# A change to a kernel

A Trainium2 kernel in raw Bass. Each change is traced through the code before it is run; then its result is given, and at the end why.

## The inputs

From the reference program:

~~~python
kernel_name = 'mk_recurrent_d1_jaxref_r4_53a5fc'
~~~

The reference program's inputs, by name, type and shape:

~~~text
L0_attn_x: float32 [1, 2048, 512]
L0_attn_Wq: float32 [512, 2048]
L0_attn_Wk: float32 [512, 2048]
L0_attn_Wv: float32 [512, 2048]
L0_attn_Wz: float32 [512, 2048]
L0_attn_Wa: float32 [512, 16]
L0_attn_Wb: float32 [512, 16]
L0_attn_conv_q_w: float32 [2048, 4]
L0_attn_conv_k_w: float32 [2048, 4]
L0_attn_conv_v_w: float32 [2048, 4]
L0_attn_norm_w: float32 [2048]
L0_attn_Wout: float32 [2048, 512]
L0_ffn_up_weight: float32 [2048, 512]
L0_ffn_down_weight: float32 [512, 2048]
L0_ffn_up_scale: float32 [2048]
L0_ffn_down_scale: float32 [512]
L0_ffn_output_scale: float32 [1]
~~~

## The kernel

This version passes the check below. Parts that the changes do not touch are left out, as marked.

~~~python
import concourse.bass as bass
from concourse import mybir
from contextlib import ExitStack
def gated_recurrent_block_kernel(
    nc: bass.Bass,
    x: bass.AP,
    wq: bass.AP,
    wk: bass.AP,
    wv: bass.AP,
    wz: bass.AP,
    wa: bass.AP,
    wb: bass.AP,
# ... lines 13 to 22 left out
    masks: bass.AP,
# ... lines 24 to 26 left out
):
# ... lines 28 to 31 left out
    P = 128
    S, HID = x.shape
    KT = HID // P
    HD = wq.shape[1]
    D = P
    H = HD // D
# ... lines 38 to 40 left out
    G = S // CH
    BC = CH // P
    NB = S // P
    LAGS = 4
    HALO = LAGS - 1
    TAPS = 4
    BW = P + LAGS
    AB = 2 * H
    LN_EPS, RMS_EPS, NORM_FLOOR = 1e-5, 1e-6, 1e-24
    SCALE = float(D) ** -0.5
    C_ID, C_SEL, C_HALO, C_BAND, C_PER = 0, P, 2 * P, 3 * P, 3 * P + BW
    o_scratch = nc.dram_tensor("o_scratch", [HD, S], fp32).ap()
    def wait(eng, sem, count):
        if isinstance(count, int) and count <= 0:
            return
        eng.wait_ge(sem, count)
    top = ExitStack()
    with top:
        def sb(name, shape, dt=fp32, at=top):
            return at.enter_context(nc.sbuf_tensor(name, shape, dt))
        def sem(name, at=top):
            return at.enter_context(nc.semaphore(name))
        const = sb("const", [P, masks.shape[1]])
        neg_half = sb("neg_half", [P, 2 * NB])
        x_hi = sb("x_hi", [P, KT, S], f32r)
        x_lo = sb("x_lo", [P, KT, S], f32r)
# ... lines 67 to 73 left out
        up_raw = sb("up_raw", [P, 2, KT, WG * P])
# ... lines 75 to 85 left out
        def sum_squares(bank, blocks):
            for b in blocks:
                last = nc.tensor.matmul(bank[:, 2 * b:2 * b + 2], sq_sum[:, b * P:(b + 1) * P],
                                        ones[:, :], start=True, stop=True)
            return last
        ident = const[:, C_ID:C_ID + P]
        sel_own = const[:, C_SEL:C_SEL + P]
        sel_next = const[:, C_HALO:C_HALO + P]
        band = const[:, C_BAND:C_BAND + BW]
        period = const[:, C_PER:C_PER + LAGS]
        banks = [top.enter_context(nc.psum_tensor(f"bank{i}", [P, 512], fp32)) for i in range(4)]
# ... lines 97 to 99 left out
        with att:
            cw = {n: sb(f"cw_{n}", [P, H * TAPS], at=att) for n in "qkv"}
            gate0 = sb("gate0", [P, NB, H * LAGS], at=att)
            raw = {n: sb(f"raw_{n}", [P, KT, D], at=att) for n in "qkvz"}
            w_hi = {n: sb(f"whi_{n}", [P, KT, D], f32r, at=att) for n in "qkvz"}
            w_lo = {n: sb(f"wlo_{n}", [P, KT, D], f32r, at=att) for n in "qkvz"}
# ... lines 106 to 113 left out
def attention(nc, env):
    (fp32, f32r, ALU, ACT, P, S, HID, KT, H, D, CH, G, BC, NB, LAGS, HALO, TAPS, BW, AB, SCALE, LN_EPS,
     NORM_FLOOR, sb, sem, wait) = (
        env[n] for n in ("fp32", "f32r", "ALU", "ACT", "P", "S", "HID", "KT", "H", "D", "CH", "G", "BC", "NB",
                         "LAGS", "HALO", "TAPS", "BW", "AB", "SCALE", "LN_EPS", "NORM_FLOOR", "sb", "sem",
                         "wait"))
    (const, neg_half, x_hi, x_lo, sq_sum, ident, sel_own, sel_next, band, period, banks, pair, banks2, cw, gate0,
     raw, w_hi, w_lo, raw_in, whi_done, wlo_done, w_slice, nw_sb, us_sb, o_scratch, up_raw, down_raw, ones,
     ones_set, o_stored) = (
        env[n] for n in ("const", "neg_half", "x_hi", "x_lo", "sq_sum", "ident", "sel_own", "sel_next", "band",
                         "period", "banks", "pair", "banks2", "cw", "gate0", "raw", "w_hi", "w_lo", "raw_in",
                         "whi_done", "wlo_done", "w_slice", "nw_sb", "us_sb", "o_scratch", "up_raw",
                         "down_raw", "ones", "ones_set", "o_stored"))
    sum_squares, SQ_EARLY = env["sum_squares"], env["SQ_EARLY"]
    NC = H * G
    HALF = D // 2
    with ExitStack() as ctx:
# ... lines 131 to 135 left out
        rot = {"q": sb("rot_q", [P, S + LAGS], at=ctx), "k": sb("rot_k", [P, S], at=ctx)}
        norms = sb("norms", [P, 2, 2 * BC], at=ctx)
        rnorm = sb("rnorm", [P, 2, 2 * BC], at=ctx)
        rq_x = sb("rq_x", [P, BC, LAGS], at=ctx)
        rq_parts = sb("rq_parts", [P, (NB + 1), 2, LAGS], f32r, at=ctx)
        sel_r = sb("sel_r", [P, 2, P], f32r, at=ctx)
        gate_k = sb("gate_k", [P, G, BC, LAGS], at=ctx)
        gates = sb("gates", [P, BC, LAGS], at=ctx)
        coef = sb("coef", [P, 2, BC, BW], at=ctx)
        v_tok = sb("v_tok", [P, NB, D], at=ctx)
# ... lines 146 to 149 left out
        bank_tqv, bank_tk = banks[2], banks[3]
# ... lines 151 to 156 left out
        xt = [home.rearrange("p (b d) -> p b d", b=BC) for home in homes]
        spare = flat(coef[:, :, :, :], 4)
        stats = spare[:, 0:6 * NB].rearrange("p (b n) -> p b n", b=NB)
        mean_var = spare[:, 6 * NB:8 * NB].rearrange("p (b n) -> p b n", b=NB)
        rstd = spare[:, 8 * NB:9 * NB]
        ab_raw, ab_hi, ab_lo = raw["z"], w_hi["z"], w_lo["z"]
        ab_t = rot["q"][0:AB, 0:S]
        ab = out_sq[:, :].rearrange("p (b n) -> p b n", b=NB)
        bx = flat(v_tok[:, :, :], 3)[:, 0:(NB + 1) * H * LAGS].rearrange(
            "p (b h r) -> p b h r", b=NB + 1, h=H)
        ab_banks = (pair[:, 0:CH], pair[:, CH:2 * CH], banks2[0][:, :], banks2[1][:, :])
# ... lines 168 to 174 stand in the diff
        ab_in = sem("ab_in", ctx)
        stats_done = sem("stats_done", ctx)
        moments = sem("moments", ctx)
        var_eps = sem("var_eps", ctx)
        rstd_done = sem("rstd_done", ctx)
        normed = sem("normed", ctx)
        turned_x = sem("turned_x", ctx)
        hi_done = sem("hi_done", ctx)
        lo_done = sem("lo_done", ctx)
        abw_hi = sem("abw_hi", ctx)
        abw_lo = sem("abw_lo", ctx)
# ... lines 186 to 190 left out
        picked = sem("picked", ctx)
        prod_done = sem("prod_done", ctx)
# ... lines 193 to 199 left out
        conv_done = {n: sem(f"conv_done_{n}", ctx) for n in "qkv"}
# ... lines 201 to 203 left out
        turned_v = sem("turned_v", ctx)
        norms_done = sem("norms_done", ctx)
# ... lines 206 to 224 left out
        def back(h, g, k):
            h2, g2 = (h, g - k) if g >= k else (h - 1, g - k + G)
            if isinstance(h2, int) and not 0 <= h2 < H:
                return None
            return h2, g2
# ... lines 230 to 236 left out
            for g in range(G):
                step(H - 1, g)
            for g in range(3):
                step(H, g)
        def is_start(h, g):
            return isinstance(h, int) and h == 0 and g == 0
        def is_last(h):
            return isinstance(h, int) and h >= H - 1
        def cols(g):
            return slice(g * CH, (g + 1) * CH)
# ... lines 247 to 256 stand in the diff
            sp.dma_start(ab_raw[:, :, H:AB], env["wb"].rearrange("(t p) n -> p t n", p=P)).then_inc(ab_in, 16)
            load_x(2)
            load_x(3)
            for n in "qkv":
                sp.dma_start(raw[n][:, :, :], w_slice(n, 0)).then_inc(raw_in[n], 16)
            for n in "qkv":
                sp.dma_start(cw[n][:, :], env[f"conv_{n}"]).then_inc(small_in, 16)
            sp.dma_start(nw_sb[:, :], env["norm_w"]).then_inc(small_in, 16)
            sp.dma_start(us_sb[:, :], env["up_scale"]).then_inc(small_in, 16)
            sp.dma_start(cos[:, :], env["rope_cos"]).then_inc(tables_in, 16)
            sp.dma_start(sin[:, :], env["rope_sin"]).then_inc(tables_in, 16)
            wait(sp, abw_lo, 1)
# ... lines 269 to 273 left out
            def step(h, g):
# ... lines 275 to 281 left out
                if not (isinstance(h, int) and h >= H):
                    for n in "qk":
                        wait(sp, conv_done[n], 3 * c + 3)
                        wait(sp, rope_done[n], 3 * (c - 1))
                        for to, frm in ((0, HALF), (HALF, 0)):
                            sp.dma_start(swapped[n][to:to + HALF, g % 2, :], y[n][frm:frm + HALF, g % 2, :]
                                         ).then_inc(swap_in[n][g % 2], 16)
                if at := back(h, g, 3):
                    h3, g3 = at
                    wait(sp, o_done, c - 2)
                    sp.dma_start(o_scratch[bass.ds(h3 * D, D), cols(g3)], o_buf[:, g3 % 2, :]
                                 ).then_inc(o_stored[g3 % 2], 16)
            for i in range(2):
                env["load_ffn_weights"](sp, i)
# ... lines 296 to 318 stand in the diff
                                        ALU.subtract).then_inc(wlo_done[n], 1)
            for n in "qkvz":
                split_lo(n, 0)
            pool.wait_ge(const_in, 16)
            pool.wait_ge(gate_done, 2)
            def step(h, g):
                c = h * G + g
                if at := back(h, g, 1):
                    h1, g1 = at
                    blocks = slice(g1 * BC, (g1 + 1) * BC)
                    wait(pool, floor_done, c)
                    nc.gpsimd.tensor_tensor(rnorm[:, g1 % 2, :], norms[:, g1 % 2, :],
                                            neg_half[:, 0:2 * BC], ALU.pow).then_inc(root_done, 1)
                    wait(pool, root_done, c)
                    wait(pool, rq_done, c - 1)
                    spread = (rnorm[:, g1 % 2, 0:BC][:, :, None].broadcast_to([P, BC, LAGS]),
                              period[:, None, :].broadcast_to([P, BC, LAGS]))
                    nc.gpsimd.tensor_tensor(rq_x[:, :, :], *spread, ALU.mult).then_inc(rq_spread, 1)
                    wait(pool, rq_picked, c - 3)
                    nc.gpsimd.tensor_tensor(rq_parts[:, blocks, 0, :], *spread, ALU.mult).then_inc(rq_spread, 1)
                    wait(pool, rq_spread, 2 * c)
                    nc.gpsimd.tensor_tensor(rq_parts[:, blocks, 1, :], rq_x[:, :, :],
                                            rq_parts[:, blocks, 0, :].bitcast(fp32), ALU.subtract
                                            ).then_inc(rq_done, 1)
                    wait(pool, gates_done, c - 3)
                    nc.gpsimd.tensor_tensor(
                        gate_k[:, g1, :, :], gate0[:, blocks, bass.ds(h1 * LAGS, LAGS)],
                        rnorm[:, g1 % 2, BC:2 * BC][:, :, None].broadcast_to([P, BC, LAGS]),
                        ALU.mult).then_inc(rnorm_done, 1)
                if g == 1 and back(h, g, 0) and not (isinstance(h, int) and h == 0):
# ... lines 349 to 354 left out
        def _(act):
            act.wait_ge(const_in, 16)
            nc.scalar.activation(sel_r[:, :, :].rearrange("p a n -> p (a n)"), const[:, P:3 * P], ACT.Copy
                                 ).then_inc(sel_done, 1)
            act.wait_ge(ab_in, 32)
            nc.scalar.activation(ab_hi[:, :, :], ab_raw[:, :, :], ACT.Copy).then_inc(abw_hi, 1)
            for b in range(NB):
                act.wait_ge(turned_x, b + 1)
                nc.scalar.activation(x_hi[:, :, b * P:(b + 1) * P],
                                     banks[b % 4][:, :].rearrange("p (t n) -> p t n", t=KT),
                                     ACT.Copy).then_inc(hi_done, 1)
                if b >= NB - 3:
                    n = "qkv"[b - NB + 3]
# ... lines 368 to 381 left out
            def silu_and_tap(n, bank, h, g, c):
                wait(act, proj_done[n], c + 1)
                wait(act, conv_done[n], 3 * (c - 1))
                nc.scalar.activation(u[n][:, g % 2, HALO:], bank[:, :], ACT.Silu).then_inc(silu_done[n], 1)
                wait(act, conv_done[n], 3 * c)
                wait(act, silu_done[n], 2 * c + 1)
                if n == "v":
                    wait(act, turned_v, c - 1)
# ... lines 390 to 400 left out
            def step(h, g):
                c = h * G + g
                front = back(h, g, 0)
                if at := back(h, g, 1):
                    g1 = at[1]
                    wait(act, turned_qk, c)
                    wait(act, rnorm_done, c - 2)
                    for i, bank in enumerate((bank_tqv, bank_tk)):
                        for b in range(BC):
                            block_of = bank[:, b * P:(b + 1) * P]
                            last = nc.scalar.activation(block_of, block_of, ACT.Square,
                                                        accum_out=norms[:, g1 % 2, i * BC + b:i * BC + b + 1])
                    last.then_inc(norms_done, 1)
                if front:
                    silu_and_tap("q", bank_qv, h, g, c)
                if front:
                    silu_and_tap("k", bank_kz, h, g, c)
                if at := back(h, g, 1):
                    g1 = at[1]
                    wait(act, turned_v, c)
                    wait(act, out_done, c - 3)
                    nc.scalar.activation(v_tok[:, g1 * BC:(g1 + 1) * BC, :],
                                         bank_tqv[:, :].rearrange("p (b d) -> p b d", b=BC),
# ... lines 424 to 426 left out
                if front:
# ... lines 428 to 431 left out
                if back(h, g, 3):
# ... lines 433 to 435 left out
                if is_start(h, g):
                    for i in range(2):
                        part = gate0[:, i * HALF_NB:(i + 1) * HALF_NB, :]
                        act.wait_ge(prod_done, i + 1)
                        nc.scalar.activation(part, part, ACT.Tanh, scale=0.5).then_inc(tanh_done, 1)
                if at := back(h, g, 2):
                    g2 = at[1]
                    wait(act, proj_done["z"], c - 1)
                    wait(act, o_done, c - 3)
                    nc.scalar.activation(z_act[:, g2 % 2, :], bank_kz[:, :], ACT.Silu).then_inc(z_done, 1)
                if g == 1 and front and not (isinstance(h, int) and h == 0):
                    split_hi("z", h, c - 2)
# ... lines 448 to 482 stand in the diff
            dve.wait_ge(ab_done, 1)
            dve.wait_ge(const_in, 16)
            for r in range(LAGS):
                nc.vector.tensor_scalar(bx[:, 0:NB, :, r], ab[:, :, H:AB], period[:, r:r + 1], None, ALU.mult
                                        ).then_inc(bx_done, 1)
            dve.wait_ge(tables_in, 32)
            def conv_tap(n, i, h, g, c):
                if i == 1:
                    wait(dve, tap_done[n], c + 1)
                else:
                    wait(dve, conv_done[n], 3 * c + i - 1)
                nc.vector.scalar_tensor_tensor(
                    y[n][:, g % 2, :], u[n][:, g % 2, i:i + CH], cw[n][:, bass.ds(h * TAPS + i, 1)],
                    y[n][:, g % 2, :], ALU.mult, ALU.add).then_inc(conv_done[n], 1)
            def rope(n, i, g, c):
                to, sw = rot[n][:, cols(g)], swapped[n][:, g % 2, :]
                if i == 0:
                    wait(dve, conv_done[n], 3 * c + 3)
                    wait(dve, scores_done, c - 3)
                    op = nc.vector.tensor_tensor(to, y[n][:, g % 2, :], cos[:, cols(g)], ALU.mult)
                elif i == 1:
                    wait(dve, swap_in[n][g % 2], 32 * (c // 2 + 1) if isinstance(c, int) else
                         c * 16 + (32 if g % 2 == 0 else 16))
                    op = nc.vector.tensor_tensor(sw, sw, sin[:, cols(g)], ALU.mult)
                else:
                    wait(dve, rope_done[n], 3 * c + 2)
                    op = nc.vector.tensor_tensor(to, to, sw, ALU.add)
                op.then_inc(rope_done[n], 1)
            def step(h, g):
                c = h * G + g
                if at := back(h, g, 1):
                    g1 = at[1]
                    wait(dve, norms_done, c)
                    nc.vector.tensor_scalar(norms[:, g1 % 2, :], norms[:, g1 % 2, :], NORM_FLOOR, None, ALU.max
                                            ).then_inc(floor_done, 1)
                if back(h, g, 0):
# ... lines 519 to 524 stand in the diff
                    rope("k", 0, g, c)
                    conv_tap("v", 3, h, g, c)
                    for i in (1, 2):
# ... lines 528 to 541 stand in the diff
                        nc.vector.tensor_scalar(part, part, 1.0, 0.5 * SCALE, ALU.add, ALU.mult
                                                ).then_inc(gate_done, 1)
                at2, at3 = back(h, g, 2), back(h, g, 3)
                if at2:
                    h2, g2 = at2
                    w = coef[:, g2 % 2, :, :]
                    wait(dve, rq_picked, c - 1)
                    parts = bank_rq[:, 0:2 * BC * LAGS].rearrange("p (b k r) -> p b k r", b=BC, k=2)
                    nc.vector.tensor_reduce(gates[:, :, :], parts.rearrange("p b k r -> p b r k"),
                                            mybir.AxisListType.X, ALU.add).then_inc(rq_joined, 1)
                    wait(dve, rq_joined, c - 1)
                    wait(dve, rnorm_done, c - 1)
                    nc.vector.tensor_tensor(gates[:, :, :], gates[:, :, :], gate_k[:, g2, :, :], ALU.mult
# ... lines 555 to 558 left out
                    nc.vector.tensor_tensor(
                        w.rearrange("p b (a r) -> p b a r", r=LAGS),
                        scores.rearrange("p b (a r) -> p b a r", r=LAGS),
                        gates[:, :, None, :].broadcast_to([P, BC, BW // LAGS, LAGS]),
                        ALU.mult).then_inc(gated, 1)
                if at3:
# ... lines 565 to 569 left out
                    nc.vector.scalar_tensor_tensor(o_buf[:, g3 % 2, :], bank_out[:, :],
                                                   nw_sb[:, bass.ds(h3, 1)], z_act[:, g3 % 2, :],
                                                   ALU.mult, ALU.mult).then_inc(o_done, 1)
                if at2:
                    wait(dve, gated, c - 1)
                    nc.vector.tensor_tensor(w, w, band[:, None, :].broadcast_to([P, BC, BW]), ALU.mult
                                            ).then_inc(coef_done, 1)
                if at3:
                    nc.vector.tensor_tensor(sq_sum[:, cols(g3)], sq_sum[:, cols(g3)], out_sq[:, :], ALU.add
# ... lines 579 to 581 left out
        def _(pe):
            def turn_x(g):
                for b in range(g * BC, (g + 1) * BC):
                    pe.wait_ge(normed, b + 1)
                    wait(pe, lo_done, b - 3)
                    for t in range(KT):
                        last = nc.tensor.transpose(banks[b % 4][:, t * P:(t + 1) * P],
                                                   xt[g][:, b % BC, t * P:(t + 1) * P], ident)
                    last.then_inc(turned_x, 1)
            def project_ab(g):
                pe.wait_ge(lo_done, (g + 1) * BC)
                terms = [(w, part, t) for w, part in ((ab_hi, x_hi), (ab_lo, x_hi), (ab_hi, x_lo))
                         for t in range(KT)]
                for i, (w, part, t) in enumerate(terms):
                    last = nc.tensor.matmul(ab_banks[g], w[:, t, :], part[:, t, cols(g)],
                                            start=(i == 0), stop=(i == len(terms) - 1))
                last.then_inc(ab_proj, 1)
            pe.wait_ge(const_in, 16)
            turn_x(0)
            turn_x(1)
            pe.wait_ge(abw_lo, 1)
            project_ab(0)
            turn_x(2)
            project_ab(1)
            turn_x(3)
            project_ab(2)
            project_ab(3)
            pe.wait_ge(cleared, 6)
            def project(n, bank, h, g, c):
                wait(pe, wlo_done[n], h + 1)
                terms = [(w, part, t) for w, part in ((w_hi, x_hi), (w_lo, x_hi), (w_hi, x_lo))
                         for t in range(KT)]
                for i, (w, part, t) in enumerate(terms):
# ... lines 615 to 620 stand in the diff
                wait(pe, o_done, c - 3)
                if g3 > 0:
                    nc.tensor.matmul(bank_out[:, 0:LAGS], v_tok[:, g3 * BC - 1, :],
                                     coef[:, (g3 - 1) % 2, BC - 1, P:BW], start=True, stop=False,
                                     skip_group_check=True)
                for b in range(BC):
                    width = BW if b < BC - 1 else P
                    last = nc.tensor.matmul(bank_out[:, b * P:b * P + width], v_tok[:, g3 * BC + b, :],
                                            coef[:, g3 % 2, b, 0:width], start=(b == 0 and g3 == 0),
                                            stop=(b == BC - 1), skip_group_check=True)
                last.then_inc(out_done, 1)
            def step(h, g):
                c = h * G + g
                front = back(h, g, 0)
                at1, at2, at3 = (back(h, g, k) for k in (1, 2, 3))
                if at1:
                    g1 = at1[1]
                    wait(pe, v_tok_done, c - 1)
                    wait(pe, norms_done, c - 1)
                    for n, bank in (("q", bank_tqv), ("k", bank_tk)):
                        wait(pe, conv_done[n], 3 * c)
                        for b in range(BC):
                            last = nc.tensor.transpose(bank[:, b * P:(b + 1) * P],
                                                       y[n][:, g1 % 2, b * P:(b + 1) * P], ident)
                    last.then_inc(turned_qk, 1)
                if front:
                    wait(pe, silu_done["v"], 2 * c)
                    project("q", bank_qv, h, g, c)
                if is_start(h, g):
                    pe.wait_ge(abt_done, G)
                    for b in range(NB):
                        last = nc.tensor.transpose(bank_ab[:, b * AB:(b + 1) * AB], ab_t[:, b * P:(b + 1) * P],
                                                   ident[0:AB, 0:AB])
                    last.then_inc(ab_turned, 1)
                if front:
                    wait(pe, z_done, c - 2)
                    project("k", bank_kz, h, g, c)
                if is_start(h, g):
                    pe.wait_ge(bx_done, LAGS + 1)
                    for i in range(2):
                        own = bx[:, i * HALF_NB:(i + 1) * HALF_NB, :, :].rearrange("p b h r -> p (b h r)")
                        after = bx[:, i * HALF_NB + 1:(i + 1) * HALF_NB + 1, :, :].rearrange(
                            "p b h r -> p (b h r)")
# ... lines 664 to 677 stand in the diff
                if at3 and front:
                    sum_values(at3[1], c)
                if at2:
                    if front:
                        wait(pe, silu_done["k"], 2 * c + 2)
# ... lines 683 to 688 stand in the diff
                        pe.wait_ge(sq_added, NC - BC + SQ_EARLY // BC)
                        sum_squares(bank_tk, range(SQ_EARLY))
                    sum_values(at3[1], c)
                if at2:
                    g2 = at2[1]
                    ahead = 1 if g2 < G - 1 else 0
                    wait(pe, rq_done, c - 1 + ahead)
                    wait(pe, gates_done, c - 2)
                    if is_start(h, g - 2):
                        pe.wait_ge(sel_done, 1)
                    own = rq_parts[:, g2 * BC:(g2 + 1) * BC, :, :].rearrange("p b k r -> p (b k r)")
                    after = rq_parts[:, g2 * BC + 1:(g2 + 1) * BC + 1, :, :].rearrange("p b k r -> p (b k r)")
                    nc.tensor.matmul(bank_rq[:, 0:2 * BC * LAGS], sel_r[:, 0, :], own, start=True, stop=False)
                    nc.tensor.matmul(bank_rq[:, 0:2 * BC * LAGS], sel_r[:, 1, :], after, start=False, stop=True
# ... lines 703 to 706 left out
                    for b in range(BC):
                        at = (g2 * BC + b) * P
                        last = nc.tensor.matmul(scores[:, b, :], rot["k"][:, at:at + P], rot["q"][:, at:at + BW],
                                                start=True, stop=True)
                    last.then_inc(scores_done, 1)
            schedule(pe, step)
def ffn_and_output(nc, env):
    (fp32, f32r, ALU, ACT, P, S, HID, KT, H, D, HD, FT, CH, G, BC, NB, RMS_EPS, sb, sem, wait) = (
        env[n] for n in ("fp32", "f32r", "ALU", "ACT", "P", "S", "HID", "KT", "H", "D", "HD", "FT", "CH", "G",
                         "BC", "NB", "RMS_EPS", "sb", "sem", "wait"))
    (neg_half, x_hi, x_lo, sq_sum, us_sb, banks, pair, banks2, o_scratch, WG, up_raw, down_raw, up_in,
     down_in, load_ffn_weights, ones, o_stored) = (
        env[n] for n in ("neg_half", "x_hi", "x_lo", "sq_sum", "us_sb", "banks", "pair", "banks2",
# ... lines 720 to 722 left out
    x_view = env["x"].rearrange("(b p) d -> p b d", p=P)
    out_view = env["out"].rearrange("(b p) d -> p b d", p=P)
    WR = 4
    with ExitStack() as ctx:
        up_sign = sb("up_sign", [P, KT, FT * P], f32r, at=ctx)
# ... lines 728 to 734 left out
        wo_raw = sb("wo_raw", [P, KT, HID], at=ctx)
        o_raw = sb("o_raw", [P, WR, CH], at=ctx)
        mean_sq = sb("mean_sq", [P, NB], at=ctx)
        rms = sb("rms", [P, NB], at=ctx)
        assert H == G * KT and HID == CH
        def wo_tile(part, a, t):
            return part[:, t, bass.ds(a * CH, CH)]
# ... lines 742 to 760 left out
        wo_in = [sem(f"wo_in{i}", ctx) for i in range(KT)]
# ... lines 762 to 776 left out
        def is_first(n):
            return isinstance(n, int) and n == 0
        wout_at = {2 + 3 * t: t for t in range(KT)}
# ... lines 780 to 787 left out
        def _(sp):
            def load_wout(a):
                for t in range(KT):
                    wait(sp, wo_lo_done, (a - 1) * KT + t + 1)
                    sp.dma_start(wo_raw[:, t, :], env["wout"][bass.ds((a * KT + t) * D, D), :]
                                 ).then_inc(wo_in[t], 16)
# ... lines 794 to 796 left out
            def store_g(n):
                wait(sp, g_done, (n + 1) * BC)
                sp.dma_start(g_scratch[:, bass.ds(n * BC, BC), :], g_buf[:, :, :]).then_inc(g_stored, 16)
            def store_y(n):
                for b in range(BC):
                    wait(sp, y_done, n * BC + b + 1)
                    sp.dma_start(out_view[:, bass.ds(n * BC + b, 1), :], y_out[:, b:b + 1, :]
                                 ).then_inc(y_stored, 16)
            def out_chunk(n):
                for h in range(H):
                    if not is_first(n) or h >= WR:
                        wait(sp, o_lo_done, n * H + h - WR + 1)
                        load_o(n, h)
                    if h == H // 2:
                        if is_first(n):
                            wait(sp, up_signed, FT // WG)
                            wait(sp, down_signed, FT // WG)
                            wait(sp, g_stored, 16 * G)
                        else:
                            store_y(n - 1)
                        sp.dma_start(x_res, x_view[:, bass.ds(n * BC, BC), :]).then_inc(x_res_in, 16)
                        sp.dma_start(g_res, g_scratch[:, bass.ds(n * BC, BC), :]).then_inc(g_res_in, 16)
            sp.dma_start(scale_row[:, :], env["down_scale"].partition_broadcast(P)).then_inc(scale_in, 16)
            sp.dma_start(out_scale[:, :], env["output_scale"].partition_broadcast(P)).then_inc(scale_in, 16)
            for i in range(2, FT // WG):
                wait(sp, up_signed, i - 1)
                wait(sp, down_signed, i - 1)
                load_ffn_weights(sp, i)
            load_wout(0)
            for i in range(2):
                sp.wait_ge(o_stored[i], 16 * (H * G) // 2)
            for h in range(WR):
                load_o(0, h)
            with sp.Fori(1, G) as n:
                store_g(n - 1)
                load_wout(n)
            store_g(G - 1)
            out_chunk(0)
            with sp.Fori(1, G) as n:
                out_chunk(n)
            store_y(G - 1)
            sp.wait_ge(y_stored, 16 * NB)
        @block.gpsimd
        def _(pool):
            pool.wait_ge(mean_done, 1)
            nc.gpsimd.tensor_tensor(rms[:, :], mean_sq[:, :], neg_half[:, 0:NB], ALU.pow).then_inc(rms_done, 1)
        @block.scalar
        def _(act):
            def up_signs(i):
                act.wait_ge(up_in[i % 2], 16 * (i // 2 + 1))
# ... lines 847 to 852 left out
            def wout_hi(a, t):
                nc.scalar.activation(wo_tile(x_hi, a, t), wo_raw[:, t, :], ACT.Copy).then_inc(wo_hi_done, 1)
            def hidden(n, j, wout=None):
                i = n * FT + j
                if wout is not None:
                    wait(act, wo_in[wout], 16 * n)
                wait(act, up_done, i + 1)
                wait(act, hid_lo_done, i - 1)
                nc.scalar.activation(relu[:, j % 2, :], up_banks[j % 2][:, :], ACT.Relu,
                                     scale=us_sb[:, j:j + 1]).then_inc(relu_done, 1)
                wait(act, relu_done, i + 1)
                wait(act, down_done, i - 1)
# ... lines 865 to 888 stand in the diff
                more = j % WG == 0 and j // WG + 1 < FT // WG
                if more:
                    up_signs(j // WG + 1)
                hidden(0, j)
                if more:
                    down_signs(j // WG + 1)
            with act.Fori(1, G) as n:
                for j in range(FT):
                    hidden(n, j, wout_at.get(j))
                    if j == 1:
                        silu_g(n - 1)
            out_chunks(act, lambda n, sums, sums_before: out_chunk(n))
        @block.vector
        def _(dve):
            def wout_lo(a, t):
                wait(dve, wo_hi_done, a * KT + t + 1)
                nc.vector.tensor_tensor(wo_tile(x_lo, a, t), wo_raw[:, t, :],
                                        wo_tile(x_hi, a, t).bitcast(fp32), ALU.subtract
                                        ).then_inc(wo_lo_done, 1)
            def split_hidden(n, j):
                i = n * FT + j
                wait(dve, hid_hi_done, i + 1)
                wait(dve, down_done, i - 1)
# ... lines 912 to 921 stand in the diff
                if last:
                    dve.wait_ge(last_done, b + 1)
                elif b == 0:
                    wait(dve, proj_used, (n + 1) * H)
                if b == 0:
                    wait(dve, g_res_in, 16 * (n + 1))
                    wait(dve, x_res_in, 16 * (n + 1))
                    wait(dve, y_stored, 16 * BC * n)
                nc.vector.scalar_tensor_tensor(
                    y_out[:, b, :], sums[b], rms[:, bass.ds(n * BC + b, 1)], g_res[:, b, :],
                    ALU.mult, ALU.mult).then_inc(acc_read, 1)
                wait(dve, acc_read, (G + n) * BC + b + 1)
                nc.vector.tensor_tensor(y_out[:, b, :], y_out[:, b, :], x_res[:, b, :], ALU.add
# ... lines 935 to 942 stand in the diff
                    else:
                        wait(dve, proj_used, n * H + h - 1)
# ... lines 945 to 952 stand in the diff
                        finish(n - 1, h, sums_before)
            dve.wait_ge(scale_in, 32)
            nc.vector.tensor_scalar(scale_row[:, :], scale_row[:, :], out_scale[:, 0:1], None, ALU.mult
                                    ).then_inc(scaled, 1)
            dve.wait_ge(sq_total, 1)
            nc.vector.tensor_scalar(
                mean_sq[:, :], bank_sq[:, 0:2 * NB].rearrange("p (b r) -> p b r", r=2)[:, :, 0],
                1.0 / HD, RMS_EPS, ALU.mult, ALU.add).then_inc(mean_done, 1)
            dve.wait_ge(scaled, 1)
            for j in range(FT):
                split_hidden(0, j)
            with dve.Fori(1, G) as n:
                for j in range(FT):
                    split_hidden(n, j)
                    if j == 0:
                        read_acc(n - 1)
                    if j in wout_at:
                        wout_lo(n - 1, wout_at[j])
            out_chunks(dve, out_chunk)
            for b in range(BC):
                finish(G - 1, b, acc_sets[(G - 1) % 2], last=True)
        @block.tensor
        def _(pe):
            def up(n, j):
                i = n * FT + j
                if is_first(n):
                    wait(pe, up_signed, j // WG + 1)
                wait(pe, relu_done, i - 1)
                for k in range(2 * KT):
                    part, t = (x_hi, x_lo)[k // KT], k % KT
                    last = nc.tensor.matmul(up_banks[j % 2][:, :], up_sign[:, t, j * P:(j + 1) * P],
                                            part[:, t, bass.ds(n * CH, CH)],
                                            start=(k == 0), stop=(k == 2 * KT - 1))
                last.then_inc(up_done, 1)
            def down(n, j):
                if is_first(n):
                    wait(pe, down_signed, j // WG + 1)
                wait(pe, hid_lo_done, n * FT + j + 1)
                for b in range(BC):
                    if j == 0 and is_first(n) and b == 3:
                        pe.wait_ge(mean_done, 1)
                    elif j == 0:
                        wait(pe, acc_read, (n - 1) * BC + b + 1)
                    for part in (hid_hi, hid_lo):
                        last = nc.tensor.matmul(acc[b], part[:, j % 2, b * P:(b + 1) * P],
                                                down_sign[:, j, :], start=(j == 0 and part is hid_hi),
                                                stop=(j == FT - 1 and part is hid_lo))
                last.then_inc(down_done, 1)
            def ffn_chunk(n):
                for j in range(FT):
                    if j + 1 < FT:
                        up(n, j + 1)
                    elif not (isinstance(n, int) and n == G - 1):
                        up(n + 1, 0)
                    down(n, j)
            def project(h, b, sums):
                for k, (part, w) in enumerate(((o_hi, x_hi), (o_lo, x_hi), (o_hi, x_lo))):
                    last = nc.tensor.matmul(sums[b], part[:, h % 2, b * P:(b + 1) * P],
                                            wo_tile(w, h // KT, h % KT),
                                            start=(h == 0 and k == 0), stop=(h == H - 1 and k == 2))
                return last
            def out_chunk(n, sums, sums_before):
                is_final = isinstance(n, int) and n == G - 1
                for h in range(H - 2 if is_final else H):
                    if is_first(n) and (h == 0 or h >= (G - 1) * KT):
                        wait(pe, wo_lo_done, max(h + 1, (G - 1) * KT))
                    wait(pe, o_lo_done, n * H + h + 1)
                    for b in range(BC):
                        if h == 0 and is_first(n) and b >= 2:
                            pe.wait_ge(relu_done, G * FT - 3 + b)
                        elif h == 0 and not is_first(n):
                            wait(pe, acc_read, (G + n - 2) * BC + b + 1)
                        last = project(h, b, sums)
                    last.then_inc(proj_used, 1)
                if is_final:
                    for b, h in ((0, H - 2), (1, H - 2), (0, H - 1), (1, H - 1),
                                 (2, H - 2), (2, H - 1), (3, H - 2), (3, H - 1)):
                        wait(pe, o_lo_done, n * H + h + 1)
                        last = project(h, b, sums)
                        if h == H - 1:
                            last.then_inc(last_done, 1)
            env["sum_squares"](bank_sq, range(env["SQ_EARLY"], NB)).then_inc(sq_total, 1)
# ... lines 1035 to 1040 left out
def shape_constants(seq, head, lags):
# ... lines 1042 to 1044 left out
    after = own + 128
    band = np.arange(128 + lags)[None, :] - p[:, None]
    masks = np.concatenate([
# ... lines 1048 to 1058 left out
    return masks, cos, sin
def kernel(**inputs):
# ... lines 1061 to 1070 left out
    masks, cos, sin = shape_constants(seq, given["Wq"].shape[1] // heads, 4)
    arrays = {
# ... lines 1073 to 1082 left out
        "masks": masks, "rope_cos": cos, "rope_sin": sin,
# ... lines 1084 to 1094 left out
~~~

## The check

Each version is built for the chip and then run in the instruction-level simulator with its race detector on. The run must end, and the outputs must be finite and agree with the reference within bounds. A version can fail by a data race, a semaphore race, a deadlock, NaN or inf, wrong values, a read of memory that it has not written, or a refusal by the build. The simulator fills memory that was never written with NaN and refuses most reads of bytes that still belong to an earlier tile.

## Change 1, to the kernel above

~~~diff
--- before.py
+++ after.py
@@ -168,7 +168,7 @@
         bank_ab, pick_banks = pair[:, 0:CH], (pair[:, CH:2 * CH], banks2[0][:, :])
         HALF_NB = NB // 2
         const_in = sem("const_in", ctx)
-        x_in = [sem(f"x_in{g}", ctx) for g in range(G)]
+        x_in = [sem(f"x_in{i}", ctx) for i in range(BC + G - 1)]
         small_in = sem("small_in", ctx)
         ab_zeroed = sem("ab_zeroed", ctx)
         root_set = sem("root_set", ctx)
@@ -247,10 +247,12 @@
         @block.sync
         def _(sp):
             def load_x(g):
-                sp.dma_start(xt[g], env["x"].rearrange("(b p) d -> p b d", p=P)[:, g * BC:(g + 1) * BC, :]
-                             ).then_inc(x_in[g], 16)
-            load_x(0)
-            sp.dma_start(const[:, :], env["masks"]).then_inc(const_in, 16)
+                sp.dma_start(xt[g], x_view[:, g * BC:(g + 1) * BC, :]).then_inc(x_in[BC + g - 1], 16)
+            x_view = env["x"].rearrange("(b p) d -> p b d", p=P)
+            for b in range(BC):
+                sp.dma_start(xt[0][:, b, :], x_view[:, b, :]).then_inc(x_in[b], 16)
+                if b == 0:
+                    sp.dma_start(const[:, :], env["masks"]).then_inc(const_in, 16)
             load_x(1)
             wait(sp, ab_zeroed, 1)
             sp.dma_start(ab_raw[:, :, 0:H], env["wa"].rearrange("(t p) n -> p t n", p=P)).then_inc(ab_in, 16)
@@ -296,23 +298,30 @@
             schedule(sp, step)
         @block.gpsimd
         def _(pool):
+            def root_of_variance(b):
+                pool.wait_ge(moments, b + 1)
+                nc.gpsimd.tensor_scalar(rstd[:, b:b + 1], mean_var[:, b, 1:2], LN_EPS, None, ALU.add
+                                        ).then_inc(var_eps, 1)
+                pool.wait_ge(var_eps, b + 1)
+                nc.gpsimd.tensor_tensor(rstd[:, b:b + 1], rstd[:, b:b + 1], neg_half[:, b:b + 1], ALU.pow
+                                        ).then_inc(rstd_done, 1)
+            nc.gpsimd.memset(neg_half[:, :], -0.5).then_inc(root_set, 1)
             nc.gpsimd.memset(ab_raw[:, :, :], 0.0).then_inc(ab_zeroed, 1)
-            nc.gpsimd.memset(neg_half[:, :], -0.5).then_inc(root_set, 1)
+            pool.wait_ge(root_set, 1)
+            for b in range(BC):
+                root_of_variance(b)
             nc.gpsimd.memset(ones[:, :], 1.0).then_inc(ones_set, 1)
             for n in "qkv":
                 nc.gpsimd.memset(u[n][:, 0, 0:HALO], 0.0).then_inc(cleared, 1)
             nc.gpsimd.memset(rot["q"][:, S:S + LAGS], 0.0).then_inc(cleared, 1)
             nc.gpsimd.memset(rq_parts[:, NB, :, :].bitcast(fp32), 0.0).then_inc(cleared, 1)
             nc.gpsimd.memset(sq_sum[:, :], 0.0).then_inc(cleared, 1)
-            pool.wait_ge(root_set, 1)
-            for g in range(G):
-                part = slice(g * BC, (g + 1) * BC)
-                pool.wait_ge(moments, (g + 1) * BC)
-                nc.gpsimd.tensor_scalar(rstd[:, part], mean_var[:, part, 1], LN_EPS, None, ALU.add
-                                        ).then_inc(var_eps, 1)
-                pool.wait_ge(var_eps, g + 1)
-                nc.gpsimd.tensor_tensor(rstd[:, part], rstd[:, part], neg_half[:, part], ALU.pow
-                                        ).then_inc(rstd_done, 1)
+            for b in range(BC, NB):
+                root_of_variance(b)
+                if b == 2 * BC - 1:
+                    pool.wait_ge(abw_hi, 1)
+                    nc.gpsimd.tensor_tensor(ab_lo[:, :, :], ab_raw[:, :, :], ab_hi[:, :, :].bitcast(fp32),
+                                            ALU.subtract).then_inc(abw_lo, 1)
             def split_lo(n, h):
                 wait(pool, whi_done[n], h + 1)
                 nc.gpsimd.tensor_tensor(w_lo[n][:, :, :], raw[n][:, :, :], w_hi[n][:, :, :].bitcast(fp32),
@@ -448,35 +457,31 @@
             schedule(act, step)
         @block.vector
         def _(dve):
-            def moments_of(g):
-                dve.wait_ge(x_in[g], 16)
-                for b in range(g * BC, (g + 1) * BC):
-                    nc.vector.bn_stats(stats[:, b, :], xt[g][:, b % BC, :]).then_inc(stats_done, 1)
-                for b in range(g * BC, (g + 1) * BC):
-                    dve.wait_ge(stats_done, b + 1)
-                    nc.vector.bn_aggr(mean_var[:, b, :], stats[:, b, :]).then_inc(moments, 1)
+            def moments_of(b):
+                if b < BC:
+                    dve.wait_ge(x_in[b], 16)
+                elif b % BC == 0:
+                    dve.wait_ge(x_in[BC - 1 + b // BC], 16)
+                nc.vector.bn_stats(stats[:, b, :], xt[b // BC][:, b % BC, :]).then_inc(stats_done, 1)
+                dve.wait_ge(stats_done, b + 1)
+                nc.vector.bn_aggr(mean_var[:, b, :], stats[:, b, :]).then_inc(moments, 1)
             def normalize(b):
                 part = xt[b // BC][:, b % BC, :]
-                dve.wait_ge(rstd_done, b // BC + 1)
+                dve.wait_ge(rstd_done, b + 1)
                 nc.vector.tensor_scalar(part, part, mean_var[:, b, 0:1], rstd[:, b:b + 1],
                                         ALU.subtract, ALU.mult).then_inc(normed, 1)
-            moments_of(0)
-            moments_of(1)
-            for b in range(BC):
-                normalize(b)
-            for b in range(NB):
-                if b % BC == 0 and b // BC + 2 < G:
-                    moments_of(b // BC + 2)
-                if b == BC:
-                    dve.wait_ge(abw_hi, 1)
-                    nc.vector.tensor_tensor(ab_lo[:, :, :], ab_raw[:, :, :], ab_hi[:, :, :].bitcast(fp32),
-                                            ALU.subtract).then_inc(abw_lo, 1)
-                if b + BC < NB:
-                    normalize(b + BC)
+            def x_low(b):
                 dve.wait_ge(hi_done, b + 1)
                 nc.vector.tensor_tensor(
                     x_lo[:, :, b * P:(b + 1) * P], banks[b % 4][:, :].rearrange("p (t n) -> p t n", t=KT),
                     x_hi[:, :, b * P:(b + 1) * P].bitcast(fp32), ALU.subtract).then_inc(lo_done, 1)
+            for b in range(NB + 4):
+                if b < NB:
+                    moments_of(b)
+                if 2 <= b < NB + 2:
+                    normalize(b - 2)
+                if b >= 4:
+                    x_low(b - 4)
             dve.wait_ge(ab_turned, 1)
             nc.vector.tensor_copy(ab, bank_ab.rearrange("p (b n) -> p b n", b=NB)).then_inc(ab_done, 1)
             nc.vector.memset(bx[:, NB, :, :], 0.0).then_inc(bx_done, 1)
@@ -519,6 +524,16 @@
                     for i in (1, 2, 3):
                         conv_tap("q", i, h, g, c)
                         conv_tap("k", i, h, g, c)
+                if is_start(h, g):
+                    for i in range(2):
+                        blocks = slice(i * HALF_NB, (i + 1) * HALF_NB)
+                        dve.wait_ge(picked, i + 1)
+                        nc.vector.tensor_tensor(
+                            gate0[:, blocks, :].rearrange("p b (h r) -> p b h r", h=H),
+                            pick_banks[i].rearrange("p (b h r) -> p b h r", b=HALF_NB, h=H),
+                            ab[:, blocks, 0:H][:, :, :, None].broadcast_to([P, HALF_NB, H, LAGS]),
+                            ALU.mult).then_inc(prod_done, 1)
+                if back(h, g, 0):
                     conv_tap("v", 1, h, g, c)
                     rope("q", 0, g, c)
                     conv_tap("v", 2, h, g, c)
@@ -528,14 +543,6 @@
                         rope("q", i, g, c)
                         rope("k", i, g, c)
                 if is_start(h, g):
-                    for i in range(2):
-                        blocks = slice(i * HALF_NB, (i + 1) * HALF_NB)
-                        dve.wait_ge(picked, i + 1)
-                        nc.vector.tensor_tensor(
-                            gate0[:, blocks, :].rearrange("p b (h r) -> p b h r", h=H),
-                            pick_banks[i].rearrange("p (b h r) -> p b h r", b=HALF_NB, h=H),
-                            ab[:, blocks, 0:H][:, :, :, None].broadcast_to([P, HALF_NB, H, LAGS]),
-                            ALU.mult).then_inc(prod_done, 1)
                     for i in range(2):
                         part = gate0[:, i * HALF_NB:(i + 1) * HALF_NB, :]
                         dve.wait_ge(tanh_done, i + 1)
@@ -615,6 +622,13 @@
                     last = nc.tensor.matmul(bank[:, :], w[n][:, t, :], part[:, t, cols(g)],
                                             start=(i == 0), stop=(i == len(terms) - 1))
                 last.then_inc(proj_done[n], 1)
+            def turn_v(g1, c):
+                wait(pe, norms_done, c)
+                wait(pe, conv_done["v"], 3 * c)
+                for b in range(BC):
+                    last = nc.tensor.transpose(bank_tqv[:, b * P:(b + 1) * P],
+                                               y["v"][:, g1 % 2, b * P:(b + 1) * P], ident)
+                last.then_inc(turned_v, 1)
             def sum_values(g3, c):
                 wait(pe, coef_done, c - 2)
                 wait(pe, v_tok_done, c - 2)
@@ -664,14 +678,8 @@
                         nc.tensor.matmul(pick_banks[i], sel_own, own, start=True, stop=False)
                         nc.tensor.matmul(pick_banks[i], sel_next, after, start=False, stop=True
                                          ).then_inc(picked, 1)
-                if at1:
-                    g1 = at1[1]
-                    wait(pe, norms_done, c)
-                    wait(pe, conv_done["v"], 3 * c)
-                    for b in range(BC):
-                        last = nc.tensor.transpose(bank_tqv[:, b * P:(b + 1) * P],
-                                                   y["v"][:, g1 % 2, b * P:(b + 1) * P], ident)
-                    last.then_inc(turned_v, 1)
+                if at1 and front:
+                    turn_v(at1[1], c)
                 if front:
                     wait(pe, silu_done["q"], 2 * c + 2)
                     project("v", bank_qv, h, g, c)
@@ -683,6 +691,8 @@
                     else:
                         wait(pe, z_done, c - 2)
                     project("z", bank_kz, at2[0], at2[1], c - 2)
+                if at1 and not front:
+                    turn_v(at1[1], c)
                 if at3 and not front:
                     if not at2:
                         pe.wait_ge(ones_set, 1)
@@ -865,24 +875,24 @@
                 nc.scalar.activation(hid_hi[:, j % 2, :], relu[:, j % 2, :], ACT.Copy).then_inc(hid_hi_done, 1)
                 if wout is not None:
                     wout_hi(n - 1, wout)
-            def silu_g(n):
-                for b in range(BC):
+            def silu_g(n, blocks=range(BC)):
+                for b in blocks:
                     wait(act, acc_read, n * BC + b + 1)
                     nc.scalar.activation(g_buf[:, b, :], g_buf[:, b, :], ACT.Silu).then_inc(g_done, 1)
             def out_chunk(n):
                 for h in range(H):
-                    if is_first(n) and h < KT:
-                        act.wait_ge(wo_in[h], 16 * G)
+                    if is_first(n) and BC < h <= BC + KT:
+                        act.wait_ge(wo_in[h - BC - 1], 16 * G)
                         act.wait_ge(up_done, G * FT)
-                        wout_hi(G - 1, h)
+                        wout_hi(G - 1, h - BC - 1)
                     wait(act, o_in[h % WR], 16 * (n * (H // WR) + h // WR + 1))
                     if is_first(n) and h < 2:
                         act.wait_ge(down_done, G * FT - 1 + h)
                     else:
                         wait(act, proj_used, n * H + h - 1)
                     nc.scalar.activation(o_hi[:, h % 2, :], o_raw[:, h % WR, :], ACT.Copy).then_inc(o_hi_done, 1)
-                    if is_first(n) and h == 1:
-                        silu_g(G - 1)
+                    if is_first(n) and 1 <= h <= BC:
+                        silu_g(G - 1, [h - 1])
             up_signs(0)
             down_signs(0)
             for j in range(FT):
@@ -912,10 +922,10 @@
                 nc.vector.tensor_tensor(hid_lo[:, j % 2, :], relu[:, j % 2, :],
                                         hid_hi[:, j % 2, :].bitcast(fp32), ALU.subtract
                                         ).then_inc(hid_lo_done, 1)
-            def read_acc(n):
+            def read_acc(n, blocks=range(BC)):
                 wait(dve, down_done, (n + 1) * FT)
                 wait(dve, g_stored, 16 * n)
-                for b in range(BC):
+                for b in blocks:
                     nc.vector.tensor_tensor(g_buf[:, b, :], acc[b], scale_row[:, :], ALU.mult
                                             ).then_inc(acc_read, 1)
             def finish(n, b, sums, last=False):
@@ -935,8 +945,8 @@
                                         ).then_inc(y_done, 1)
             def out_chunk(n, sums, sums_before):
                 for h in range(H):
-                    if is_first(n) and h < KT:
-                        wout_lo(G - 1, h)
+                    if is_first(n) and BC < h <= BC + KT:
+                        wout_lo(G - 1, h - BC - 1)
                     wait(dve, o_hi_done, n * H + h + 1)
                     if is_first(n) and h < 2:
                         dve.wait_ge(down_done, G * FT - 1 + h)
@@ -945,8 +955,8 @@
                     nc.vector.tensor_tensor(o_lo[:, h % 2, :], o_raw[:, h % WR, :],
                                             o_hi[:, h % 2, :].bitcast(fp32), ALU.subtract
                                             ).then_inc(o_lo_done, 1)
-                    if is_first(n) and h == 1:
-                        read_acc(G - 1)
+                    if is_first(n) and 1 <= h <= BC:
+                        read_acc(G - 1, [h - 1])
                     if is_first(n) and h == H - 1:
                         dve.wait_ge(rms_done, 1)
                     if not is_first(n) and h < BC:
~~~

### Trace

1. Hunks in order.
- `x_in`: `BC + G - 1` semaphores instead of G.
- Sync `load_x`: block 0 of x goes in as BC DMAs on `x_in[0..BC-1]`; later groups use `x_in[BC+g-1]`.
- Pool: `root_of_variance(b)` per block (`rstd`, `moments`, `var_eps`, `rstd_done`); memsets reordered; `ab_lo` subtraction moved here.
- Vector preamble: `moments_of`, `normalize`, `x_low` run as one skewed loop.
- Vector step: the `prod_done` products move before `conv_tap("v", 1, ...)`.
- PE: `turn_v` is factored out, and in the drain it comes after `project("z")`.
- FFN scalar and vector: last `silu_g`/`read_acc` spread over `1 <= h <= BC`; last `wout_hi`/`wout_lo` moved to `BC < h <= BC + KT`.

2. Sizes. A `[P, 512]` bank is viewed as `"p (t n) -> p t n", t=KT` and then filled by 128-wide transposes, so KT = 4 and HID = 512. The code asserts `HID == CH`, so CH = 512 and BC = 4. `ab_banks` has four entries indexed by g and all four of `project_ab(0..3)` are called, so G = 4, NB = 16, H = G*KT = 16. WR = 4 is printed.

3. x loads. There are 7 semaphores. Block loads use 0..3; `load_x(1..3)` use 4, 5, 6. `moments_of(4)` waits on `x_in[3+1]`, b = 8 on 5, b = 12 on 6. Each semaphore has a single DMA, so 16 means landed, which agrees with the Trainium skill's DMA page on the full count. `x_view` is assigned before the first call of `load_x`. This closes.

4. Can the skewed preamble lock? Iteration 2 of the vector loop runs `normalize(0)`, waiting on `rstd_done` 1; pool needs `moments` 1, given at iteration 0. Iteration 4: `x_low(0)` needs `hi_done` 1, hence `turned_x` 1, hence `normed` 1 from iteration 2. A middle trip, 12: `x_low(8)` needs `turned_x` 9. PE reaches block 8 after `abw_lo` 1 and `project_ab(0)`, which needs `lo_done` 4 from iteration 7. Pool gives `abw_lo` after root 7, whose moments come at iteration 7; `abw_hi` depends only on constants and `ab_in`, and `ab_zeroed` precedes the first root. Last trip, 19: `x_low(15)` needs `normed` 16 from iteration 17 and `lo_done` 12 from iteration 15. No cycle.

5. Does `ab_lo` on pool lose an order? It reads `ab_raw` and `ab_hi` after `abw_hi` 1, which ACT signals after `ab_in` 32. Sync still holds `wait(sp, abw_lo, 1)` before the omitted lines 269 to 273. SBUF operands are legal for pool, and `split_lo` uses the same operand kinds. `neg_half` is covered by `wait_ge(root_set, 1)`; `pow` reads `rstd` after `var_eps` b+1. Those orders hold in the printed lines.

6. Gate products earlier. They wait on `picked` i+1. PE issues the picks after `project("k")` and before `project("v")`, needing only `bx_done` from the vector preamble. The q and k taps ahead of them need PE projections that come earlier. ACT's tanh waits on `prod_done`, now earlier. No cycle is added.

7. `turn_v`. The changed order occurs only at step (H, 0), where at1 holds and front does not. `project("z")` waits on `z_done` c-2, met by ACT in step c-1. ACT waits for `turned_v` c before its z Silu, and PE gives it right after issuing z. `turn_v` itself waits on `norms_done` c, which ACT gives at the start of step c from `turned_qk`, issued earlier by PE. This order drains.

8. Last wout tiles. At h = 5..8, ACT runs `wout_hi(3, 0..3)` and vector `wout_lo(3, 0..3)`, reaching `wo_lo_done` 13..16. PE first needs 13 at h = 12; at h = 0 it needs only 12, met in the loops. That order is sound in itself.

9. Spread of `silu_g(G - 1, [h - 1])`. On ACT at n = 0: h = 1 gives block 0, h = 2 block 1, h = 3 block 2, h = 4 block 3. Each stands after that h's `o_hi` activation, so the last `g_done`, number 16, comes only after ACT has passed, at h = 4, `wait(act, o_in[h % WR], 16 * (n * (H // WR) + h // WR + 1))`. With n = 0 and h = 4 this is `o_in[0]` at least 16*(0+1+1) = 32. Who gives the second 16?

10. Sync queue in program order: `for h in range(WR): load_o(0, h)` fills h = 0..3, then the loop of `store_g(n - 1)`/`load_wout(n)` for n = 1..3, then `store_g(G - 1)`, then `out_chunk(0)`. `load_o(0, 4)` is first issued inside `out_chunk(0)` (`h >= WR`). `store_g(3)` begins with `wait(sp, g_done, (n + 1) * BC)`, that is 16. `g_done` has 12 from chunks 0..2, and 13, 14, 15 from h = 1, 2, 3.

11. Does anything else break this? `load_o`'s body is omitted, but the h = 0 wait of 16 and the h = 4 wait of 32 on one semaphore show that a second load into slot 0 is required, and no other printed call makes one for h = 4 before `store_g(3)`. Vector's `read_acc(3, [3])` also sits after its h = 4 wait on `o_hi_done` 5, so `acc_read` 16 is behind the same block. In the old code all four blocks were done at h = 1, with `o_raw` slots 0..3 preloaded, so sync was released before h = 4.

12. The cycle: sync waits for `g_done` 16; ACT can give it only after `o_in[0]` reaches 32; that DMA stands behind sync's wait. It is independent of timing. No earlier race was found in the printed lines, and the attention changes appear sound. The forecast is that the run stops in the first output chunk with sync, ACT and vector waiting for ever.

Verdict before the run: it deadlocks (chance of passing: 3 in 100).

### Result

The version deadlocked.

~~~text
DeadlockException: Deadlock detected!
simulate(): machine quiescent with 40 timeline(s) still parked — deadlock:
  core 0 I-4391: parked on SemWait { wait: SyncWait { sync_type: semaphore, id: 202, ant_name: Some("g_done"), wait_mode: sem_ge_imm, wait_value: Some(16), wait_reg: None }, receive_overhead_ns: 0 }
  core 0 I-4949: parked on SemWait { wait: SyncWait { sync_type: semaphore, id: 208, ant_name: Some("o_in0"), wait_mode: sem_ge_imm, wait_value: Some(32), wait_reg: None }, receive_overhead_ns: 4 }
  core 0 I-5375: parked on SemWait { wait: SyncWait { sync_type: semaphore, id: 214, ant_name: Some("o_hi_done"), wait_mode: sem_ge_imm, wait_value: Some(5), wait_reg: None }, receive_overhead_ns: 11 }
  core 0 I-6731: parked on SemWait { wait: SyncWait { sync_type: semaphore, id: 215, ant_name: Some("o_lo_done"), wait_mode: sem_ge_imm, wait_value: Some(5), wait_reg: None }, receive_overhead_ns: 29 }
~~~

## Trying a fix

Steps 9 to 12 found it: sync parks on `g_done` 16, ACT on `o_in0` 32, vector on `o_hi_done` 5, PE on `o_lo_done` 5. Moving sync's last `store_g` behind the h = 4 load breaks the cycle and keeps the spread over four trips.

~~~diff
--- before.py
+++ after.py
@@ -822,4 +822,5 @@
                             wait(sp, up_signed, FT // WG)
                             wait(sp, down_signed, FT // WG)
+                            store_g(G - 1)
                             wait(sp, g_stored, 16 * G)
                         else:
@@ -841,5 +842,4 @@
                 store_g(n - 1)
                 load_wout(n)
-            store_g(G - 1)
             out_chunk(0)
             with sp.Fori(1, G) as n:
~~~

Sync now issues loads 4 to 8 after `o_lo_done` 1 to 5, so ACT gets `o_in[0]` 32 and reaches `g_done` 16 at h = 4. The store still precedes the `g_stored` wait and the `g_res` load. Its increment follows vector's wait for 48. PE needs nothing from this store during chunk 0. The remaining risk is a fault the deadlock hid, such as a buffer alias in left-out lines. Chance of passing: 88 in 100.

The patched version passed the check.

The pass confirms that chunk 0 drains with the last store at h = 8 and with the spread and the other hunks kept; no hunk was tested alone, and the patched version was not run on a chip. The patch cures the fault. It gives up the early issue of the last store, now behind loads 4 to 8. "PE needs nothing from this store during chunk 0" is false: load 9 follows sync's `wait(sp, g_stored, 16 * G)`.

## Why change 1 failed

An in-order queue may not wait for a count whose last increment needs something that the same queue issues later. The rule comes from the code's program order and counts. Before the change all four blocks ran at h = 1, which needed only the slots preloaded by `for h in range(WR)`, so sync was released before it had to refill one. A chip would likely hang too, since the Trainium skill's DMA page puts a DMA's semaphore wait on the issuing sequencer; not run.

The trace in hindsight. Steps 9, 10 and 12 decided it and hold: the two counts and the store that stands ahead of the refill are read from printed lines. Step 11 rested on the left-out body of `load_o`; the parked `o_in0` wait bears its inference out. Step 2 inferred shapes from views and asserts, and the reported 16, 32 and 5 fit BC = 4 and WR = 4. That the run got as far as the output chunk shows that the preamble, the earlier gate products and the moved `turn_v` did not hang on that run, and the patched version keeps them and passes. Step 1 misnames one thing: the BC DMAs on `x_in[0..BC-1]` carry group 0 of x, that is blocks 0 to BC - 1, one block each, and not block 0 alone; the forecast does not rest on it.

To carry over. When work that raises a semaphore is moved later in a loop on one engine, check each wait it now stands behind against what the consumer's in-order queue issues only after its own wait on that semaphore; here the DMA refilling slot 0 stood behind the store.
